# A change to a kernel

A Trainium2 kernel in raw Bass. Each change is traced through the code before it is run; then its result is given, and at the end why.

## The inputs

The reference program's inputs, by name, type and shape:

~~~text
x: float32 [3125, 256]
src: int32 [100000]
dst: int32 [100000]
edge_attr_128: float32 [100000, 128]
edge_weight: float32 [100000]
edge_weight_n2: float32 [100000]
L0_gnn_W1: float32 [256, 256]
L0_gnn_W2: float32 [256, 256]
L1_gnn_Wn: float32 [256, 256]
L1_gnn_bn: float32 [256]
L1_gnn_We: float32 [256, 128]
L1_gnn_be: float32 [256]
L1_gnn_attn: float32 [1, 1, 256]
L2_gnn_gamma: float32 [256]
L2_gnn_beta: float32 [256]
L2_gnn_W_in: float32 [256, 256]
L2_gnn_b_in: float32 [256]
L2_gnn_W_out: float32 [256, 256]
L2_gnn_b_out: float32 [256]
L2_gnn_W_x2i: float32 [512, 512]
L2_gnn_b_x2i: float32 [512]
L2_gnn_W_h2h: float32 [256, 512]
L3_gnn_W_conv: float32 [256, 128]
L3_gnn_b_conv: float32 [128]
L3_gnn_W_lin: float32 [128, 64]
L3_gnn_b_lin: float32 [64]
L3_gnn_W_dec1: float32 [64, 128]
L3_gnn_b_dec1: float32 [128]
L3_gnn_W_dec2: float32 [128, 256]
L3_gnn_b_dec2: float32 [256]
~~~

## The kernel

This version passes the check below. Parts that the changes do not touch are left out, as marked.

~~~python
import concourse.bass as bass
from concourse import mybir
from contextlib import ExitStack
fp32 = mybir.dt.float32
bf16 = mybir.dt.bfloat16
i32 = mybir.dt.int32
ALU = mybir.AluOpType
ACT = mybir.ActivationFunctionType
AX = mybir.AxisListType
ds = bass.ds
N = 3125
E = 100000
D = 256
DE = 128
P = 125
NB = N // P
EC = E // P
L = 128
# ... lines 19 to 23 left out
NC = (E + BUCKETS * L) // L + (G - 1) * NB
# ... lines 25 to 71 left out
    def sb(self, name, shape, dt=fp32):
        return self.ctx.enter_context(self.nc.sbuf_tensor(f"{self.tag}_{name}", shape, dt))
# ... lines 74 to 115 left out
class Ring:
    def __init__(self, s, parts):
        self.parts = parts
        self.buf = s.sb("ring", [L, RING, len(parts), G * P], bf16)
        self.landed = [s.sem(f"landed{r}") for r in range(RING)]
        self.arrived = s.sem("arrived")
    def on_sp(self, sp, k, read):
        hot = k["hot"]
        def load(g, j):
            for n, part in enumerate(self.parts):
                sp.dma_start(self.buf[:, j % RING, n, :], hot[ds(g, 1), :, part, :].rearrange("o p n -> (o p) n")
                             ).then_inc(self.landed[j % RING], 16)
# ... lines 128 to 130 left out
        sp.wait_ge(self.landed[0], n)
        sp.sem_inc(self.arrived, 1)
        with sp.Fori(0, turns_of(sp, k)) as i:
            for j in range(RING):
                g = RING * i + j
                sp.wait_ge(self.landed[(j + 1) % RING], n * (i + (j + 1) // RING) + n)
# ... lines 137 to 141 left out
        for j in range(RING - 1):
            sp.wait_ge(self.landed[j], n * turns + n)
# ... lines 144 to 150 left out
def phase_count(nc, k, src, dst, w_in, w_out, we, be, attn, A, B, X):
    ctx = ExitStack()
    with ctx:
# ... lines 154 to 184 left out
        with nc.Block() as block:
# ... lines 186 to 230 left out
            def _(dve):
# ... lines 232 to 277 left out
                chain(v.tensor_scalar(nch[:, :], tot[:, :], (L - 1) / 2.0, 1.0 / L, ALU.add, ALU.mult))
# ... lines 279 to 294 left out
                chain(v.tensor_scalar(f["base"][:, :], first[:, :], float(L), -float(L * MID), ALU.mult, ALU.add))
# ... lines 296 to 348 left out
def phase_front(nc, k, edge_attr, A, X):
    ctx = ExitStack()
    with ctx:
# ... lines 352 to 356 left out
        T = X[:, :, :].rearrange("p b n -> p (b n)")[:, 0:2 * NB * P].rearrange("p (h s q) -> p h s q", h=2, s=NB)
# ... lines 358 to 369 left out
        pick_d, hist = b.sb("pick_d", [L, NB, NB], bf16), b.sb("hist", [NB, P])
        ring = b.sb("ring", [L, RING, 2, G * P], bf16)
# ... lines 372 to 397 left out
        with nc.Block() as block:
# ... lines 399 to 435 left out
            def _(dve):
# ... lines 437 to 460 left out
                def pick(chain, i, u):
                    g = 4 * i + u
                    for t in range(2):
                        half = slice(C // 2 * t, C // 2 * t + C // 2)
# ... lines 465 to 471 left out
                def place(chain, i, u):
# ... lines 473 to 476 left out
                    chain(v.tensor_scalar(chk[:, :], spot[:, :], (P - L + 1) / 2.0, 1.0 / L, ALU.add, ALU.mult))
                    chain(v.tensor_scalar(chk[:, :], chk[:, :], MAGIC, None, ALU.add))
                    chain(v.tensor_scalar(chk[:, :], chk[:, :], -MAGIC, None, ALU.add))
                    chain(v.scalar_tensor_tensor(spot[:, :], chk[:, :], -float(L), spot[:, :], ALU.mult, ALU.add))
# ... lines 481 to 528 left out
                chain(v.tensor_tensor(pick_d[:, :, :], io25[:, :].unsqueeze(2).to_broadcast([L, NB, NB]),
                                      io25[:, :].unsqueeze(1).to_broadcast([L, NB, NB]), ALU.is_equal))
# ... lines 531 to 549 left out
                chain(v.tensor_scalar(rq, row_at, -float(NB // 2), 1.0 / NB, ALU.add, ALU.mult))
                chain(v.tensor_scalar(rq, rq, MAGIC, None, ALU.add))
                chain(v.tensor_scalar(rq, rq, -MAGIC, None, ALU.add))
                chain(v.scalar_tensor_tensor(row_at, rq, -float(NB), row_at, ALU.mult, ALU.add))
                chain(v.tensor_scalar(k["tile_at"][:, :], row_at, float(TS), None, ALU.mult))
                chain(v.tensor_scalar(k["parts_at"][SRC][:, :], row_at, 3.0, None, ALU.mult))
                dve.wait_ge(rowed, 5)
                chain(v.tensor_copy(f["need_at"][:, :], pN[0:1, 0:NGA]))
                dve.sem_inc(tabled, 1)
                with dve.Fori(0, turns_of(dve, k) + 1) as i:
                    for j in range(RING):
                        g = RING * i + j
                        dve.wait_ge(used, g + 1)
                        dve.wait_ge(saved[j], 16 * i + 16)
                        dve.wait_ge(fetched[j], 16 * i + 16)
                        for c in range(G):
                            for field in (SRC, DST):
                                ins = v.tensor_scalar(ring[:, j, field, c * P:(c + 1) * P], k["iota_bf"][:, :],
                                                      word(k, G * g + c, field), None, ALU.is_equal)
                        ins.then_inc(hots, 1)
                dve.wait_ge(tallied, 1)
                v.tensor_reduce(hist[:, :], pD.rearrange("b (c q) -> b q c", c=4), AX.X, ALU.add).then_inc(tallied, 1)
                dve.wait_ge(tallied, 3)
                v.tensor_scalar(deg[:, :], pH[0:P, 0:NB], 1.0, None, ALU.add).then_inc(shifted, 1)
                dve.wait_ge(rooted, 1)
                v.reciprocal(k["dinv"][:, :], root[:, :]).then_inc(rooted, 1)
                dve.wait_ge(rooted, 2)
            @block.scalar
            def _(act):
                def high(i, u):
                    g, h = 4 * i + u, u % 2
                    act.wait_ge(counted, g + 1 + HEAD)
                    act.wait_ge(looked, 2 * g - 2 + HEAD)
                    nc.scalar.copy(theirs[0:NB, h, :, P:P + NB], pC[h].rearrange("b (c s) -> b c s", s=NB)).then_inc(highs, 1)
                def low(i, u):
                    g, h = 4 * i + u, u % 2
                    act.wait_ge(negated, g + 1 + HEAD)
                    nc.scalar.copy(theirs[0:NB, h, :, P + NB:W2], pC[h].rearrange("b (c s) -> b c s", s=NB)).then_inc(lows, 1)
                def rank(i, u, t):
                    g = 4 * i + u
                    act.wait_ge(picked, 2 * g + t + 1 + HEAD)
                    act.wait_ge(placed, g - 3 - u % 2 + HEAD)
                    for c in range(C // 2):
                        ins = nc.scalar.activation(pL[t][:, c, 0:P], pL[t][:, c, 0:P], ACT.Sign,
                                                   accum_out=order[:, u, C // 2 * t + c:C // 2 * t + c + 1])
                    ins.then_inc(ranked, 1)
                def put_logit(i, u):
                    g = 4 * i + u
                    act.wait_ge(dotted, g + 1 + HEAD)
                    nc.scalar.activation(stage[:, ds(g * C, C), EDGE], dot[:, u, :], ACT.Identity, bias=f["becol"][:, :]
                                         ).then_inc(staged, 1)
                def turn(i, first):
                    for u in range(4):
                        high(i, u)
                        if not (first and u < 2):
                            rank(i - (u < 2), (u - 2) % 4, 1)
                            put_logit(i - (u < 2), (u - 2) % 4)
                        low(i, u)
                        if not (first and u < 1):
                            rank(i - (u < 1), (u - 1) % 4, 0)
                for sem in (highs, lows, ranked, staged):
                    act.sem_inc(sem, HEAD)
                turn(0, True)
                with act.Fori(1, TURNS) as i:
                    turn(i, False)
                rank(TURNS - 1, 2, 1)
                put_logit(TURNS - 1, 2)
                rank(TURNS - 1, 3, 0)
                rank(TURNS - 1, 3, 1)
                put_logit(TURNS - 1, 3)
                act.wait_ge(tabled, 1)
                for sem in stored:
                    act.sem_inc(sem, 16)
                with act.Fori(0, NB // 5) as i:
                    for j in range(5):
                        d = 5 * i + j
                        g1 = act.value_load(k["group_start"][0:1, ds(d + 1, 1)], min_val=1, max_val=NG)
                        act.wait_ge(used, g1 + RING)
                        act.wait_ge(stored[j % 2], 16 * (i * len(range(j % 2, 5, 2)) + j // 2) + 16)
                        for t0, t1 in ((0, 16), (16, NB)):
                            nc.scalar.copy(T[:, j % 2, t0:t1, :], tiles_of(ps)[:, t0:t1, 0:P]).then_inc(moved, 1)
                        act.wait_ge(moved, 2 * d + 2)
                        act.dma_start(k["counts"][ds(d, 1)].rearrange("o p n -> (o p) n"),
                                      T[:, j % 2, :, :].rearrange("p s q -> p (s q)")).then_inc(stored[j % 2], 16)
                act.wait_ge(shifted, 1)
                nc.scalar.activation(root[:, :], deg[:, :], ACT.Sqrt).then_inc(rooted, 1)
                act.wait_ge(stored[0], 16 + 16 * 15)
                act.wait_ge(stored[1], 16 + 16 * 10)
            @block.tensor
            def _(pe):
                t_ = nc.tensor
                def carry(i, u):
                    g, h = 4 * i + u, u % 2
                    pe.wait_ge(lows, g + HEAD)
                    pe.sem_inc(carried, 1)
                    for t in range(2):
                        part = theirs[0:NB, 1 - h, C, P + NB * t:P + NB * t + NB]
                        ins = t_.matmul(pC[h], eye[:, :], part.unsqueeze(1).to_broadcast([NB, C + 1, NB]), start=False, stop=False,
                                        skip_group_check=True)
                    ins.then_inc(counted, 1)
                def count(i, u):
                    g, h = 4 * i + u, u % 2
                    pe.wait_ge(lows, g - 1 + HEAD)
                    pe.wait_ge(cols_hot, g + 1 + HEAD)
                    t_.matmul(pC[h][:, 0:1], k["zeros_bf"][0:P, 0:NB], k["zeros_bf"][0:P, 0:1], start=True, stop=False,
                              skip_group_check=True)
                    for c in range(C):
                        t_.matmul(pC[h][:, NB * (c + 1):NB * (C + 1)], ohd[:, u, c, :],
                                  ohs[:, u, c, :].unsqueeze(1).to_broadcast([P, C - c, NB]), start=False, stop=False,
                                  skip_group_check=True)
                def negate(i, u):
                    g, h = 4 * i + u, u % 2
                    pe.wait_ge(highs, g + 1 + HEAD)
                    pe.sem_inc(carried, 1)
                    t_.matmul(pC[h], minus[:, :], theirs[0:NB, h, :, P:P + NB], start=False, stop=False,
                              skip_group_check=True).then_inc(negated, 1)
                def look(i, u):
                    g, h = 4 * i + u, u % 2
                    pe.wait_ge(rows_hot, g + 1 + HEAD)
                    pe.wait_ge(lows, g + 1 + HEAD)
                    for t in range(2):
                        pe.wait_ge(ranked, 2 * g - 1 + t + HEAD)
                        for c in range(C // 2):
                            n = C // 2 * t + c
                            ins = t_.matmul(pL[t][:, c, 0:W2], mine[:, h, n, :], theirs[:, h, n, :], start=True, stop=True)
                        ins.then_inc(looked, 1)
                def turn(i, first, last):
                    for u in range(4):
                        carry(i, u)
                        if not (last and u == 3):
                            count(i + (u + 1) // 4, (u + 1) % 4)
                        negate(i, u)
                        if not (first and u == 0):
                            look(i - (u == 0), (u - 1) % 4)
                for sem in (counted, negated, looked):
                    pe.sem_inc(sem, HEAD)
                for q in range(5):
                    ins = t_.matmul(pF[0:P, 0:5], f["shift"][:, NB * (4 - q):NB * (9 - q)], f["first"][:, 5 * q:5 * q + 5],
                                    start=(q == 0), stop=(q == 4))
                ins.then_inc(firsts, 1)
                pe.wait_ge(based, 1)
                count(0, 0)
                turn(0, True, False)
                with pe.Fori(1, TURNS - 1) as i:
                    turn(i, False, False)
                turn(TURNS - 1, False, True)
                look(TURNS - 1, 3)
                pe.wait_ge(listed, 1)
                for h in range(4):
                    w = NCA // 4
                    if h >= 2:
                        pe.wait_ge(packed, h - 1)
                    t_.matmul(pR[0:1, h % 2, 0:w], k["ones"][0:P, 0:1], acc[:, h * w:(h + 1) * w], start=True, stop=True
                              ).then_inc(rowed, 1)
                pe.wait_ge(needed, 1)
                t_.matmul(pN[0:1, 0:NGA], f["last"][:, :], begun[:, :], start=True, stop=True).then_inc(rowed, 1)
                pe.wait_ge(tabled, 1)
                pe.sem_inc(used, RING)
                at = Offsets(pe, b, "at", k["tile_at"], (NB - 1) * TS)
                at.load(0)
                zero_tiles(nc, k, ps, 0, 8)
                with pe.Fori(0, NB // 5) as i:
                    for j in range(5):
                        d = 5 * i + j
                        g0, g1 = group_range(pe, k, d)
# ... lines 715 to 754 left out
def phase_lookup(nc, k, tag, part, values, per_turn, finish, prepare=None):
    ctx = ExitStack()
    with ctx:
# ... lines 758 to 761 left out
        ident_bf = s.sb("ident_bf", [L, L], bf16)
        turned = s.sb("turned", [P, 2, G * L], bf16)
        pt = s.ps("pt", [128, 2, G * L])
        pz = s.ps("pz", [128, 2, 512])
        z = s.sb("z", [L, 2, 2 * G])
# ... lines 767 to 771 left out
        with nc.Block() as block:
# ... lines 773 to 776 left out
            def _(pe):
                t_ = nc.tensor
                def turn(g, j):
                    pe.wait_ge(ring.arrived, g + 1)
                    pe.wait_ge(copied, g + 1)
                    for c in range(G):
                        ins = t_.matmul(pt[0:P, j % 2, L * c:L * c + L], ring.buf[:, j, 0, c * P:(c + 1) * P], ident_bf[:, :],
                                        start=True, stop=True)
                    ins.then_inc(flipped, 1)
                def look(i, g, j):
# ... lines 787 to 791 left out
                    for c in range(G):
# ... lines 793 to 795 left out
                        ins = t_.matmul(pz[0:L, j // 2, o:o + 3], turned[:, j % 2, L * c:L * c + L], v3f[:, ds(four[c % 4], 3)],
# ... lines 797 to 822 left out
            def _(dve):
# ... lines 824 to 836 left out
                with dve.Fori(0, turns_of(dve, k)) as i:
                    for h in range(2):
# ... lines 839 to 841 left out
                        chain(v.tensor_reduce(z[:, h, :], pz[0:L, h, 0:6 * G].rearrange("p (c t) -> p c t", t=3), AX.X, ALU.add))
# ... lines 843 to 846 left out
def phase_greatest(nc, k, logit, negated, scratch):
    ctx = ExitStack()
    with ctx:
        s = Scope(nc, ctx, "max")
        ring = Ring(s, (DST,))
        far = s.sb("far", [L, 2, G * P], bf16)
        floor = s.sb("floor", [L, G * P])
        top8 = s.sb("top8", [L, 2, G * P])
        tops = s.sb("tops", [L, NB, P])
        ps = s.ps("ps", [128, 4096])
        greatest, diag, ones = s.sb("greatest", [P, NB]), scratch[:, :, 0:P], s.sb("ones", [P, L])
# ... lines 858 to 861 left out
        with nc.Block() as block:
# ... lines 863 to 866 left out
            def _(dve):
# ... lines 868 to 893 left out
                v.tensor_reduce(greatest[:, :], ps[0:P, 0:NB * L].rearrange("p (b l) -> p b l", l=L), AX.X, ALU.max).then_inc(ended, 1)
# ... lines 895 to 899 left out
                v.tensor_copy(negated, ps[:, 0:NB * L].rearrange("p (b l) -> p b l", l=L)[:, :, 0:P]).then_inc(ended, 1)
# ... lines 901 to 916 left out
            def _(pe):
                pe.wait_ge(joined, NB)
                for b in range(NB):
                    ins = nc.tensor.transpose(ps[0:P, L * b:L * b + L], tops[:, b, :], k["ident"][:, :])
# ... lines 921 to 923 left out
                for b in range(NB):
                    ins = nc.tensor.matmul(ps[:, L * b:L * b + P], ones[:, :], diag[:, b, :], start=True, stop=True)
# ... lines 926 to 963 left out
def phase_gemm(nc, k, tag, X, weights, width, rows, chained, epilogue, fetch=None):
    KC = D // 128
    ctx = ExitStack()
    with ctx:
        s = Scope(nc, ctx, tag)
        xt = s.sb("xt", [128, 2, KC, P])
        w = s.sb("w", [128, KC, width])
        tiles = {name: s.sb(name, [P, vec.shape[-1]]) for name, vec in rows.items()}
        pt = s.ps("pt", [128, 2, 512])
        po = s.ps("po", [128, 2, 512])
# ... lines 974 to 977 left out
        with nc.Block() as block:
# ... lines 979 to 995 left out
            def _(pe):
# ... lines 997 to 1002 left out
                def multiply(d, h):
                    copied.after(pe, d)
                    finished.freed(pe, d)
                    for t in range(KC):
                        ins = t_.matmul(po[0:P, h, 0:width], xt[:, h, t, :], w[:, t, :], start=(t == 0), stop=(t == KC - 1))
# ... lines 1008 to 1019 left out
            def _(dve):
                dve.wait_ge(ready, n_ready)
                finished.begin(dve)
                def step(d, h, n):
                    chain = Chain(dve, chain_sem, d * chained)
                    multiplied.after(dve, d)
                    epilogue(dve, chain, d, po[0:P, h, :], tiles)
# ... lines 1027 to 1030 left out
PIECES = 5
PB = NB // PIECES
LOOK = 2 * PIECES
class Linear:
    KC = D // 128
    def __init__(self, nc, s, k, x, rowed, weights, rows, chained, finish):
# ... lines 1037 to 1041 left out
        self.pt, self.po = s.ps("pt", [128, 2, 512]), s.ps("pl", [128, 2, 512])
# ... lines 1043 to 1052 left out
    def pe(self, pe, q, d, h, n):
# ... lines 1054 to 1060 left out
        if q == 3:
# ... lines 1062 to 1064 left out
            for t in range(self.KC):
                ins = t_.matmul(self.po[0:P, h, 0:D], self.xt[:, h, t, :], self.w[:, t, :], start=(t == 0), stop=(t == self.KC - 1))
# ... lines 1067 to 1077 left out
    def dve(self, dve, d, h, n):
        chain = Chain(dve, self.chain_sem, d * self.chained)
        self.multiplied.after(dve, d)
        self.finish(dve, chain, d, self.po[0:P, h, :], self.tiles)
# ... lines 1082 to 1085 left out
class Decoder:
    CHAINED = 2 + RowNorm.CHAINED
    def __init__(self, nc, s, k, x, rowed, X, a, out):
        self.nc, self.k, self.x, self.rowed, self.X, self.a, self.out = nc, k, x, rowed, X, a, out
        self.H0, self.H1 = a["L3_gnn_W_lin"].shape
        H0, H1 = self.H0, self.H1
        self.ht, self.zt, self.dt = s.sb("ht", [H0, 2, P]), s.sb("zt", [H1, 2, P]), s.sb("dt", [H0, 2, P])
        self.wl, self.w1, self.w2 = s.sb("wl", [H0, H1]), s.sb("w1", [H1, H0]), s.sb("w2", [H0, D])
        self.bl, self.b1, self.b2 = s.sb("bl", [H1, 1]), s.sb("b1", [H0, 1]), s.sb("b2", [P, D])
        self.r, self.y = s.sb("r", [P, 2, D]), s.sb("y", [P, 2, D])
        self.pt, self.pz, self.pd = (s.ps(n, [128, 512]) for n in ("pt", "pz", "pd"))
        self.po = s.ps("pl", [128, 2, 512])
        self.nm = RowNorm(s)
        self.tiles = {"bc": s.sb("bc", [P, DE])}
        self.ready, self.chain_sem = s.sem("ready"), s.sem("lchain")
        self.turned, self.copied, self.lined, self.z_ready, self.decoded, self.d_ready = (
            Count(s, n) for n in ("turned", "copied", "lined", "z_ready", "decoded", "d_ready"))
        self.multiplied, self.finished = (Count(s, n, 2) for n in ("multiplied", "finished"))
        self.stored = [s.sem(f"stored{h}") for h in range(2)]
    def load(self, sp):
        a = self.a
        sp.dma_start(self.wl[:, :], a["L3_gnn_W_lin"]).then_inc(self.ready, 16)
        sp.dma_start(self.w1[:, :], a["L3_gnn_W_dec1"]).then_inc(self.ready, 16)
        sp.dma_start(self.w2[:, :], a["L3_gnn_W_dec2"]).then_inc(self.ready, 16)
        sp.dma_start(self.bl[:, :], a["L3_gnn_b_lin"].unsqueeze(1)).then_inc(self.ready, 16)
        sp.dma_start(self.b1[:, :], a["L3_gnn_b_dec1"].unsqueeze(1)).then_inc(self.ready, 16)
        load_rows(sp, [(self.b2, a["L3_gnn_b_dec2"]), (self.tiles["bc"], a["L3_gnn_b_conv"])], self.ready)
    def pe_begin(self, pe):
        self.multiplied.begin(pe)
    def pe(self, pe, q, d, h, n):
        t_ = self.nc.tensor
        if q == 0:
            self.rowed.after(pe, d)
            t_.transpose(self.pt[:, 0:P], self.x[:, h, :], self.k["ident"][0:P, 0:P]).then_inc(self.turned.sem, 1)
        if q == 1:
            pe.wait_ge(self.ready, 16 * 7)
            self.copied.after(pe, d)
            t_.matmul(self.pz[0:self.H1, 0:P], self.wl[:, :], self.ht[:, h, :], start=True, stop=True).then_inc(self.lined.sem, 1)
        if q == 2:
            self.z_ready.after(pe, d)
            t_.matmul(self.pd[0:self.H0, 0:P], self.w1[:, :], self.zt[:, h, :], start=True, stop=True).then_inc(self.decoded.sem, 1)
        if q == 3:
            self.d_ready.after(pe, d)
            self.finished.freed(pe, d)
            t_.matmul(self.po[0:P, h, 0:D], self.dt[:, h, :], self.w2[:, :], start=True, stop=True).then_inc(self.multiplied.sem, 1)
    def act_begin(self, act):
        act.wait_ge(self.ready, 16 * 7)
    def act(self, act, d, h, n):
        sc = self.nc.scalar
        self.turned.after(act, d)
        sc.copy(self.ht[:, h, :], self.pt[:, 0:P]).then_inc(self.copied.sem, 1)
        self.lined.after(act, d)
        sc.activation(self.zt[:, h, :], self.pz[0:self.H1, 0:P], ACT.Identity, bias=self.bl[:, :]).then_inc(self.z_ready.sem, 1)
        self.decoded.after(act, d)
        self.multiplied.freed(act, d)
        sc.activation(self.dt[:, h, :], self.pd[0:self.H0, 0:P], ACT.Relu, bias=self.b1[:, :]).then_inc(self.d_ready.sem, 1)
        self.nm.on_act(self.nc, act, d, h)
    def dve_begin(self, dve):
        dve.wait_ge(self.ready, 16 * 7)
        self.finished.begin(dve)
    def dve(self, dve, d, h, n):
        v = self.nc.vector
        chain = Chain(dve, self.chain_sem, d * self.CHAINED)
        self.multiplied.after(dve, d)
        chain(v.tensor_tensor(self.r[:, h, :], self.po[0:P, h, 0:D], self.b2[:, :], ALU.add))
        chain(v.tensor_tensor(self.r[:, h, :], self.r[:, h, :], row(self.X, d)[:, 0:D], ALU.add))
        dve.wait_ge(self.stored[h], 16 * n + 16)
        self.nm.on_dve(self.nc, dve, chain, d, h, self.r[:, h, :], self.y[:, h, :])
        assert chain.n == self.CHAINED
        dve.sem_inc(self.finished.sem, 1)
    def pool(self, pool):
        def step(d, h, n):
            pool.wait_ge(self.finished.sem, d + 3)
            pool.dma_start(self.out[ds(d, 1)].rearrange("o p n -> (o p) n"), self.y[:, h, :]).then_inc(self.stored[h], 16)
        for h, sem in enumerate(self.stored):
            pool.dma_start(self.k["spare"][6 + h:7 + h, :], self.k["ones"][0:1, :]).then_inc(sem, 16)
        blocks_of(pool, step)
        pool.wait_ge(self.stored[0], 16 * 14)
        pool.wait_ge(self.stored[1], 16 * 13)
def phase_conv(nc, k, tag, H, width, chained, make_row, make_tail):
    ctx = ExitStack()
    with ctx:
        s = Scope(nc, ctx, tag)
        T = s.sb("T", [P, LOOK, PB * P])
        x = s.sb("x", [P, 2, width])
        tmp = s.sb("tmp", [P, 2, width])
        po = s.ps("po", [128, 2, 512])
        landed = [s.sem(f"landed{f}") for f in range(LOOK)]
        used, chain_sem = s.sem("used"), s.sem("chain")
        rowed = Count(s, "rowed", 2)
        row_of, on_act = make_row(s)
        tail = make_tail(s, x, rowed)
        with nc.Block() as block:
# ... lines 1179 to 1186 stand in the diff
                for q in range(PIECES):
                    piece(1, q)
                for d in range(2, NB):
                    for q in range(PIECES):
                        sp.wait_ge(used, PIECES * (d - 2) + q + 1)
                        piece(d, q)
            @block.tensor
            def _(pe):
# ... lines 1195 to 1201 stand in the diff
                                                   stop=(q == PIECES - 1 and t == PB - 1))
                        ins.then_inc(used, 1)
                        if not isinstance(d, int) or d > 0:
                            tail.pe(pe, q, d - 1, 1 - h, n - 1 + h)
                tail.pe_begin(pe)
                blocks_of(pe, step)
                for q in range(PIECES):
                    tail.pe(pe, q, NB - 1, (NB - 1) % 2, NB // 2)
            @block.scalar
            def _(act):
                def step(d, h, n):
                    if not isinstance(d, int) or d > 0:
                        tail.act(act, d - 1, 1 - h, n - 1 + h)
                    if on_act:
                        on_act(act, d, h, x, rowed)
                tail.act_begin(act)
                blocks_of(act, step)
                tail.act(act, NB - 1, (NB - 1) % 2, NB // 2)
            @block.vector
            def _(dve):
                def step(d, h, n):
                    if not isinstance(d, int) or d > 0:
                        tail.dve(dve, d - 1, 1 - h, n - 1 + h)
                    chain = Chain(dve, chain_sem, d * chained)
                    dve.wait_ge(used, PIECES * d + PIECES)
                    chain(nc.vector.tensor_tensor(tmp[:, h, :], po[0:P, h, 0:width], row(H, d)[:, 0:width], ALU.add))
                    row_of(dve, chain, d, h, tmp[:, h, :], x[:, h, :], tail.tiles)
                    assert chain.n == chained, (tag, chain.n)
                    dve.sem_inc(rowed.sem, 1)
                rowed.begin(dve)
                tail.dve_begin(dve)
                blocks_of(dve, step)
                tail.dve(dve, NB - 1, (NB - 1) % 2, NB // 2)
            @block.gpsimd
            def _(pool):
                tail.pool(pool)
        clear_semaphores(nc, s)
def phase_weighted(nc, k, tag, by_dst, H, width, weight, make, attention=None, scratch=None):
    ctx = ExitStack()
    with ctx:
        s = Scope(nc, ctx, tag)
        ring = Ring(s, (SRC, DST))
        lf, rf = (SRC, DST) if by_dst else (DST, SRC)
        left, right = s.sb("left", [L, PARTS, W, P]), s.sb("right", [L, PARTS, W, P])
        T = [scratch[:, :, h * P:h * P + P] if scratch is not None else s.sb(f"T{h}", [P, NB, P]) for h in range(2)]
        ps = s.ps("ps", [128, 4096])
        moved, last_moved = s.sem("moved"), s.sem("last_moved")
        left_ready, right_ready, used = (s.steps(n, PARTS, PARTS, head=1) for n in ("left", "right", "used"))
        half = 12 if by_dst else 16
        summed, read = (s.sem("summed"), s.sem("read")) if by_dst else (None, None)
        pairs = -(-NB // 2)
        multiplied, added = (None, None) if by_dst else (s.steps("multiplied", 2, pairs), s.steps("added", 2, pairs))
        product = (lambda h, n=width: ps[0:P, 3584 - 512 * (h % 2):3584 - 512 * (h % 2) + n])
        s.read = read
        hooks = make(s)
        if attention:
            logit, negated = attention
            far, power = s.sb("far", [L, 2, G * P], bf16), s.sb("power", [L, PARTS, W, P])
            measured, powered = s.sem("measured"), s.steps("powered", PARTS, PARTS, head=1)
        rights_read = measured if attention else right_ready.sem(PARTS - 1)
        def blocks(eng, step):
            for d in range(3):
                step(d, d % 2, min(d, 2))
            with eng.Fori(0, (NB - 3) // 2) as i:
                for j in range(2):
                    step(2 * i + 3 + j, (j + 1) % 2, 2)
        def tiles_full(eng, g1):
            for f in range(PARTS):
                used.freed(eng, g1, f)
        def tiles_free(eng, d, n):
            if n == 2 and by_dst:
                eng.wait_ge(summed, d - 1)
            elif n == 2:
                for h in range(2):
                    multiplied.freed(eng, d - 1, h)
        with nc.Block() as block:
            @block.sync
            def _(sp):
                ring.on_sp(sp, k, [left_ready.sem(PARTS - 1), rights_read])
            @block.tensor
            def _(pe):
                t_ = nc.tensor
                def multiply(d, h, after_last):
                    if by_dst:
# ... lines 1286 to 1288 left out
                        for q in range(NB):
                            ins = t_.matmul(product(0), T[h][:, q, :], H[:, q, 0:width], start=(q == 0), stop=(q == NB - 1))
# ... lines 1291 to 1293 left out
                    for r in range(pairs):
# ... lines 1295 to 1298 left out
                        for q in range(2 * r, min(2 * r + 2, NB)):
                            ins = t_.matmul(product(r, 2 * D)[:, q % 2 * D:q % 2 * D + D], T[h][:, q, :],
                                            row(H, d)[:, 0:width], start=True, stop=True)
# ... lines 1302 to 1327 left out
            def _(act):
# ... lines 1329 to 1341 left out
                def step(d, h, n):
# ... lines 1343 to 1350 left out
                    nc.scalar.copy(T[h][:, 0:half, :], tiles_of(ps)[:, 0:half, 0:P]).then_inc(moved, 1)
# ... lines 1352 to 1363 left out
            def _(dve):
# ... lines 1365 to 1387 left out
                def weigh(g):
                    r = dve.snap(g % RING, min_val=0, max_val=RING - 1)
                    dve.wait_ge(ring.arrived, g + 1)
                    for f in range(PARTS):
                        used.freed(dve, g, f)
                        v.tensor_tensor(right[:, f, :, :], ring.slot(r, rf, W * f, W * f + W).rearrange("p (c n) -> p c n", n=P),
                                        weight(G * g + W * f, W).unsqueeze(2).to_broadcast([L, W, P]), ALU.mult
                                        ).then_inc(right_ready.sem(f), 1)
                def step(d, h, n):
# ... lines 1397 to 1401 left out
                    if by_dst:
                        v.tensor_copy(T[h][:, half:NB, :], tiles_of(ps)[:, half:NB, 0:P]).then_inc(moved, 1)
# ... lines 1404 to 1406 left out
                    v.tensor_copy(T[h][:, NB - 1, :], tiles_of(ps)[:, NB - 1, 0:P]).then_inc(last_moved, 1)
                    v.tensor_copy(T[h][:, half:NB - 1, :], tiles_of(ps)[:, half:NB - 1, 0:P]).then_inc(moved, 1)
# ... lines 1409 to 1466 left out
def phase_gated_in(nc, k, H):
    def make(s):
        y = s.sb("y", [P, D])
        stored = s.sem("stored")
        def pool(pool):
            with pool.Fori(0, NB) as d:
                pool.wait_ge(s.read, d + 1)
                pool.dma_start(k["cat"][ds(d, 1), :, 0:D].rearrange("o p n -> (o p) n"), y[:, :]).then_inc(stored, 16)
# ... lines 1475 to 1489 left out
def phase_attention(nc, k, H, X, scratch):
    with ExitStack() as ctx:
        s = Scope(nc, ctx, "soft")
        logit = s.sb("logit", [L, NCA])
        negated = s.sb("negated", [L, NB, P])
# ... lines 1495 to 1504 left out
def phase_batch_norm(nc, k, X, Hn, Q, gamma, beta):
    PART = NB // 5
    ctx = ExitStack()
    with ctx:
# ... lines 1509 to 1514 left out
        parts = [slice(PART * f, PART * f + PART) for f in range(5)]
        with nc.Block() as block:
            @block.sync
            def _(sp):
                load_rows(sp, [(gm, gamma), (bt, beta)], loaded)
                for f, part in enumerate(parts):
                    sp.wait_ge(done, f + 1)
                    sp.dma_start(k["cat"][part, :, D:2 * D].rearrange("b p n -> p b n"), Hn[:, part, 0:D]).then_inc(stored, 16)
# ... lines 1523 to 1559 left out
def phase_gates(nc, k, X, a_out, w_x2i, b_x2i, w_h2h, w_conv, out):
    KC, LAG = 3 * D // 128, 2
    ctx = ExitStack()
    with ctx:
# ... lines 1564 to 1571 left out
        pt, po = s.ps("pt", [128, 2, 1024]), s.ps("po", [128, 2, 512])
        py, pw = s.ps("py", [128, 512]), s.ps("pw", [128, 512])
# ... lines 1574 to 1587 left out
        with nc.Block() as block:
            @block.sync
            def _(sp):
                def fetch(f):
                    part = slice(5 * f, 5 * f + 5)
                    sp.dma_start(a_in[:, part, :], k["cat"][part, :, 0:D].rearrange("b p n -> p b n")).then_inc(fetched[f], 16)
                    sp.dma_start(Hn[:, part, :], k["cat"][part, :, D:2 * D].rearrange("b p n -> p b n")).then_inc(fetched[f], 16)
# ... lines 1595 to 1602 left out
            def _(pe):
# ... lines 1604 to 1612 left out
                def multiply(d):
                    copied.after(pe, d)
                    biased.freed(pe, d)
                    for t in range(KC):
                        ins = t_.matmul(po[0:P, d % 2, :], xt[:, d % 2, t, :], w[:, t, :], start=(t == 0), stop=(t == KC - 1))
# ... lines 1618 to 1646 left out
            def _(act):
                def copy(d, h):
                    turned.after(act, d)
                    multiplied.freed(act, d)
                    nc.scalar.copy(xt[:, h, :, :], pt[:, h, 0:KC * 128].rearrange("p (t q) -> p t q", q=128)[:, :, 0:P]
                                   ).then_inc(copied.sem, 1)
                def copy_y(d, h):
                    y_turned.after(act, d)
                    nc.scalar.copy(yt[:, h, :, :], py[:, 0:256].rearrange("p (t q) -> p t q", q=128)[:, :, 0:P]
                                   ).then_inc(y_copied.sem, 1)
                def step(d, h, last, lag):
                    if lag:
                        copy_y(d - LAG, h)
                    if last != NB - 1:
                        copy(d + 1, 1 - h)
                    biased.after(act, d)
                    finished.freed(act, d)
                    nc.scalar.activation(gate[:, h, 0:D], pre[:, h, 0:D], ACT.Tanh, scale=0.5)
                    nc.scalar.activation(gate[:, h, D:2 * D], pre[:, h, D:2 * D], ACT.Tanh).then_inc(gated.sem, 1)
                    nm.on_act(nc, act, d, h)
                for c in (copied, gated):
                    c.begin(act)
                copy(0, 0)
                lagged(act, step)
                for d in range(NB - LAG, NB):
                    copy_y(d, d % 2)
            @block.vector
            def _(dve):
                v = nc.vector
                def scale_y(d):
                    y_multiplied.after(dve, d)
                    v.tensor_scalar(row(out, d)[:, 0:DE], pw[0:P, 0:DE], k["dinv"][:, ds(d, 1)], None, ALU.mult
                                    ).then_inc(y_scaled.sem, 1)
                def step(d, h, last, lag):
                    chain = Chain(dve, chain_sem, d * PER)
                    if lag:
                        scale_y(d - LAG)
                    multiplied.after(dve, d)
                    gated.freed(dve, d)
                    chain(v.tensor_tensor(pre[:, h, :], po[0:P, h, :], bias[:, :], ALU.add))
                    dve.sem_inc(biased.sem, 1)
                    gated.after(dve, d)
                    new = gate[:, h, D:2 * D]
                    chain(v.tensor_tensor(r[:, h, :], row(Hn, d), new, ALU.subtract))
                    chain(v.scalar_tensor_tensor(r[:, h, :], gate[:, h, 0:D], 1.0, r[:, h, :], ALU.add, ALU.mult))
                    chain(v.scalar_tensor_tensor(r[:, h, :], r[:, h, :], 0.5, new, ALU.mult, ALU.add))
                    chain(v.tensor_tensor(r[:, h, :], r[:, h, :], row(X, d), ALU.add))
                    nm.on_dve(nc, dve, chain, d, h, r[:, h, :], row(X, d))
                    assert chain.n == PER
                    dve.sem_inc(finished.sem, 1)
                dve.wait_ge(ready, 64)
                for c in (biased, finished):
                    c.begin(dve)
                lagged(dve, step)
                for d in range(NB - LAG, NB):
                    scale_y(d)
        clear_semaphores(nc, s)
def ones_column(nc, A):
    with ExitStack() as ctx:
        s = Scope(nc, ctx, "one")
        with nc.Block() as block:
            @block.vector
            def _(dve):
                nc.vector.memset(A[:, :, D:D + 1], 1.0)
def build_program(nc, a, out):
    ctx = ExitStack()
    with ctx:
        s = Scope(nc, ctx, "all")
        def dram(name, shape):
            return nc.dram_tensor(name, shape, fp32).ap()
        X, A, B = s.sb("X", [P, NB, D]), s.sb("A", [P, NB, D + 1]), s.sb("B", [P, NB, D])
        columns = (lambda q: A[:, :, :].rearrange("p b n -> p (b n)")[:, EC * q:EC * q + EC])
        k = {
            "iota": s.sb("iota", [128, P]), "iota_bf": s.sb("iota_bf", [128, P], bf16),
            "ones": s.sb("ones", [128, P]), "zeros_bf": s.sb("zeros_bf", [128, 512], bf16),
            "ident": s.sb("ident", [128, 128]),
            "group_start": s.sb("group_start", [1, 32], i32), "tile_at": s.sb("tile_at", [1, NCA], i32),
            "parts_at": {SRC: s.sb("parts_at", [1, NCA], i32)},
            "dinv": s.sb("dinv", [P, NB]), "hs": s.sb("hs", [P, NB]),
            "hot": nc.dram_tensor("hot", [NGA, L, 2, G * P], bf16).ap(), "slots": dram("slots", [L, NCA, F]),
            "dblk_rows": nc.dram_tensor("dblk_rows", [GP, C * P], bf16).ap(),
            "sblk_rows": nc.dram_tensor("sblk_rows", [GP, C * P], bf16).ap(),
            "counts": dram("counts", [NB, P, NB * P]), "cat": dram("cat", [NB, P, 2 * D]),
            "edges": s.sb("edges", [L, NCA, F]), "spare": dram("spare", [8, P]), "sent": [s.sem(f"sent{h}") for h in range(2)],
        }
        x0 = a["x"].rearrange("(b p) n -> b p n", p=P)
        v = nc.vector
        with ExitStack() as fronts:
            f = Scope(nc, fronts, "ord")
            k["front"] = {"dblk": columns(0), "sblk": columns(1),
                          "stage": B[:, :, :].rearrange("p b (c f) -> p (b c) f", f=F),
                          "iop": f.sb("iop", [128, 1]), "gp1": f.sb("gp1", [128, 1]), "io25": f.sb("io25", [128, NB]),
                          "shift": f.sb("shift", [NB, 9 * NB]), "ioc": f.sb("ioc", [128, NCA]),
                          "base": f.sb("base", [NB, NB]), "first": f.sb("first", [NB, NB]), "grp": f.sb("grp", [NB, 1]),
                          "g0": f.sb("g0", [NB, 1]), "last": f.sb("last", [NB, 1]), "need_at": f.sb("need_at", [1, NGA], i32),
                          "vrow": f.sb("vrow", [P, DE]), "becol": f.sb("becol", [P, 1])}
            phase_count(nc, k, a["src"], a["dst"], a["edge_weight"], a["edge_weight_n2"],
                        a["L1_gnn_We"], a["L1_gnn_be"], a["L1_gnn_attn"], A, B, X)
            phase_front(nc, k, a["edge_attr_128"], A, X)
        def scaled_to(out, width):
            def epilogue(dve, chain, d, po, tiles):
                chain(v.tensor_scalar(row(out, d)[:, 0:width], po[:, 0:width], k["dinv"][:, ds(d, 1)], None, ALU.mult))
            return epilogue
        def hidden(s):
            def on_row(dve, chain, d, h, t, x, tiles):
                chain(v.tensor_scalar(x, t, k["dinv"][:, ds(d, 1)], 0.0, ALU.mult, ALU.max))
            return on_row, None
        def normed(s):
            nm = RowNorm(s)
            def on_row(dve, chain, d, h, t, x, tiles):
                chain(v.scalar_tensor_tensor(t, t, k["dinv"][:, ds(d, 1)], row(X, d), ALU.mult, ALU.add))
                nm.on_dve(nc, dve, chain, d, h, t, x)
            def on_act(act, d, h, x, rowed):
                nm.on_act(nc, act, d, h)
                rowed.after(act, d)
                nc.scalar.copy(row(X, d), x[:, h, :])
            return on_row, on_act
        def with_logit(dve, chain, d, po, tiles):
            chain(v.tensor_tensor(row(A, d)[:, 0:D], po[:, 0:D], tiles["bn"][:, :], ALU.add))
            chain(v.scalar_tensor_tensor(po[:, 0:D], row(A, d)[:, 0:D], 1.0, tiles["attn"][:, :], ALU.mult, ALU.mult,
                                         accum_out=k["hs"][:, ds(d, 1)]))
        phase_gemm(nc, k, "w1", X, [(a["L0_gnn_W1"], 0, D)], D, {}, 1, scaled_to(A, D), fetch=x0)
        phase_conv(nc, k, "c1", A, D, 2, hidden, lambda s, x, rowed: Linear(
            nc, s, k, x, rowed, a["L0_gnn_W2"], {}, 1, scaled_to(B, D)))
        phase_conv(nc, k, "c2", B, D, 2 + RowNorm.CHAINED, normed, lambda s, x, rowed: Linear(
            nc, s, k, x, rowed, a["L1_gnn_WnT"],
            {"bn": a["L1_gnn_bn"], "attn": a["L1_gnn_attn"].rearrange("o h n -> (o h n)")}, 2, with_logit))
        ones_column(nc, A)
        phase_attention(nc, k, A, X, B)
        phase_batch_norm(nc, k, X, A, B, a["L2_gnn_gamma"], a["L2_gnn_beta"])
        def biased(dve, chain, d, po, tiles):
            chain(v.tensor_tensor(row(B, d), po[:, 0:D], tiles["bi"][:, :], ALU.add))
            chain(v.tensor_tensor(row(A, d)[:, 0:D], po[:, D:2 * D], tiles["bo"][:, :], ALU.add))
        phase_gemm(nc, k, "wio", A, [(a["L2_gnn_W_in"], 0, D), (a["L2_gnn_W_out"], D, D)], 2 * D,
                   {"bi": a["L2_gnn_b_in"], "bo": a["L2_gnn_b_out"]}, 2, biased)
        phase_gated_in(nc, k, B)
        phase_gated_out(nc, k, A, B)
        phase_gates(nc, k, X, B, a["L2_gnn_W_x2i"], a["L2_gnn_b_x2i"], a["L2_gnn_W_h2h"], a["L3_gnn_W_conv"], A)
        def relued(s):
            def on_row(dve, chain, d, h, t, x, tiles):
                chain(v.scalar_tensor_tensor(t, t, k["dinv"][:, ds(d, 1)], tiles["bc"][:, :], ALU.mult, ALU.add))
                chain(v.tensor_scalar(x, t, 0.0, None, ALU.max))
            return on_row, None
        phase_conv(nc, k, "c3", A, DE, 3, relued, lambda s, x, rowed: Decoder(
            nc, s, k, x, rowed, X, a, out.rearrange("(b p) n -> b p n", p=P)))
_INS = ['x', 'src', 'dst', 'edge_attr_128', 'edge_weight', 'edge_weight_n2', 'L0_gnn_W1', 'L0_gnn_W2', 'L1_gnn_Wn',
        'L1_gnn_bn', 'L1_gnn_We', 'L1_gnn_be', 'L1_gnn_attn', 'L2_gnn_gamma', 'L2_gnn_beta', 'L2_gnn_W_in', 'L2_gnn_b_in',
        'L2_gnn_W_out', 'L2_gnn_b_out', 'L2_gnn_W_x2i', 'L2_gnn_b_x2i', 'L2_gnn_W_h2h', 'L3_gnn_W_conv', 'L3_gnn_b_conv',
        'L3_gnn_W_lin', 'L3_gnn_b_lin', 'L3_gnn_W_dec1', 'L3_gnn_b_dec1', 'L3_gnn_W_dec2', 'L3_gnn_b_dec2']
def kernel(**inputs):
    import numpy as _np
    import concourse.bacc as _bacc
    from concourse import mybir as _mybir
    from concourse.bass_utils import run_bass_kernel_spmd as _run
    nc = _bacc.Bacc("TRN2", target_bir_lowering=False, num_devices=1)
    arrays, args = {}, {}
    for name in _INS:
        a = _np.asarray(inputs[name])
        if name == 'L1_gnn_Wn':
            name, a = 'L1_gnn_WnT', a.T
        a = _np.ascontiguousarray(a)
        arrays[f"in_{name}_dram"] = a
        args[name] = nc.dram_tensor(f"in_{name}_dram", a.shape, _mybir.dt.from_np(a.dtype), kind="ExternalInput").ap()
    out = nc.dram_tensor("out_0_dram", (N, D), _mybir.dt.float32, kind="ExternalOutput").ap()
    build_program(nc, args, out)
    r = _run(nc, [arrays], core_ids=[0])
    return r.results[0]["out_0_dram"]
~~~

## The check

Each version is built for the chip and then run in the instruction-level simulator with its race detector on. The run must end, and the outputs must be finite and agree with the reference within bounds. A version can fail by a data race, a semaphore race, a deadlock, NaN or inf, wrong values, a read of memory that it has not written, or a refusal by the build. The simulator fills memory that was never written with NaN and refuses most reads of bytes that still belong to an earlier tile.

## Change 1, to the kernel above

~~~diff
--- before.py
+++ after.py
@@ -1179,8 +1179,9 @@
             @block.sync
             def _(sp):
                 def piece(d, q):
-                    sp.dma_start(T[:, PIECES * (d % 2) + q, :], k["counts"][d, :, q * PB * P:(q + 1) * PB * P]
-                                 ).then_inc(landed[PIECES * (d % 2) + q], 16)
+                    for rows_of in (slice(0, 112), slice(112, P)):
+                        sp.dma_start(T[rows_of, PIECES * (d % 2) + q, :], k["counts"][d, rows_of, q * PB * P:(q + 1) * PB * P]
+                                     ).then_inc(landed[PIECES * (d % 2) + q], 16)
                 for q in range(PIECES):
                     piece(0, q)
                 tail.load(sp)
@@ -1195,7 +1196,7 @@
                 def step(d, h, n):
                     rowed.freed(pe, d)
                     for q in range(PIECES):
-                        pe.wait_ge(landed[PIECES * h + q], 16 * n + 16)
+                        pe.wait_ge(landed[PIECES * h + q], 32 * n + 32)
                         for t in range(PB):
                             ins = nc.tensor.matmul(po[0:P, h, 0:width], T[:, PIECES * h + q, t * P:(t + 1) * P],
                                                    H[:, PB * q + t, 0:width], start=(q == 0 and t == 0),
~~~

### Trace

1. Diff, in order.
   - Hunk 1, `piece(d, q)` on the sync queue in `phase_conv`: the single DMA into `T[:, PIECES * (d % 2) + q, :]` becomes two, over rows `slice(0, 112)` and `slice(112, P)`. Each adds 16 to the same `landed[PIECES * (d % 2) + q]`.
   - Hunk 2, the tensor engine's `step`: the wait on `landed[PIECES * h + q]` goes from `16 * n + 16` to `32 * n + 32`.
   - No PSUM tile, allocation or semaphore is added.

2. Coverage and shapes. `T` is `[P, LOOK, PB * P]`, which is [125, 10, 625] in fp32. The slices are rows 0..111 and 112..124, so 112 + 13 = 125 with no gap or overlap. The source `k["counts"][d, rows_of, q * PB * P:(q + 1) * PB * P]` is [112, 625] and then [13, 625], equal to the destination shapes. The column range ends at 5·625 = 3125 = NB·P for q = 4, so it stays in bounds. `d` is a Python integer at all three `piece` calls, so the plain index is legal.

3. Is a DMA starting at partition 112 legal? The quadrant starts belong to compute operands. Here dim 0 still steps one row and carries the partitions, which is what the Trainium skill's DMA page asks for. Each row is one contiguous run of 2500 bytes. The engine count k becomes 16 for 112 rows and 13 for 13 rows, against 5 for 125 rows before. Descriptor counts per engine are tiny, far below 65,535. The form is legal.

4. Can the new wait be met early, with two DMAs in flight on one semaphore? The Trainium skill's DMA page warns that a wait for a partial count can be filled by the early engine completions of the other transfer. First trip, d = 0, q = 0: slot 0 receives 16 + 16 = 32, and the wait is `32 * 0 + 32` = 32. That is the whole total of both DMAs, so neither can be missing any of its increments.

5. Could the next occupant's increments reach the count first? Slot 0 is refilled by `piece(2, 0)` after `sp.wait_ge(used, PIECES * (d - 2) + q + 1)` = 1. `used` reaches 1 only at `ins.then_inc(used, 1)`, the last matmul of the d = 0, q = 0 group, which follows the wait for 32. So at the refill the semaphore stands at exactly 32, and only the two DMAs of one piece are outstanding on it.

6. Multiplier of n, by hand. d = 1 uses slots 5..9 with h = 1, n = 0: the wait is 32, and the DMAs give 32. Middle trip d = 13, h = 1: earlier visits to that half are d = 1, 3, 5, 7, 9, 11, so n = 6 and the wait is 224. Increments through d = 13 are 7·32 = 224. Last, d = 24, h = 0: thirteen visits give 416, and n = 12 gives 416. The body of `blocks_of` is not printed, but the closing call passes `NB // 2` = 12 with d = 24, and the old wait 16n + 16 needed n to be the visit count. Doubling both sides preserves the match.

7. Is the overwrite ordered for both halves? The `used` wait stands before `piece(d, q)`, and both `dma_start` lines follow it on the sync queue, so neither is issued before the wait is met. Matmuls complete in program order, so the `used` increment on the group's last one covers all five reads of the slot. For d = 13, q = 2 the threshold is 5·11 + 3 = 58, the third piece of d = 11, which is the previous occupant of slot 7. That is the right reader.

8. Deadlock? Ten pieces go out without waits (d = 0 and 1), with `tail.load(sp)` between them. The load's own totals, such as `16 * 7` in `Decoder`, sit on `ready` and not on `landed`. Twenty DMAs instead of ten add no wait. Every tensor wait has its 32 increments from DMAs already issued, or issued once an earlier `used` value arrives. No cycle forms.

9. Other readers of `landed`: the list is local to `phase_conv`, and its printed body has only the one wait. The final waits reach 416 on slots 0..4 and 384 on slots 5..9, all increments made, so `clear_semaphores(nc, s)` finds none in flight. All three calls, c1, c2 and c3, share this code and change together.

10. Weighing: no fault was found in bytes, counts or order. The riskiest new access is the 13-row DMA sharing a semaphore with the 112-row one. `pe.wait_ge(landed[PIECES * h + q], 32 * n + 32)` closes it, with the `used` wait keeping the next pair out. The forecast is a pass.

Verdict before the run: it passes the check (chance of passing: 95 in 100).

### Result

The version passed the check. It also gave the right result on a Trainium2 chip.

## Why change 1 passed

A near version produced NaN or inf:

~~~text
NonfiniteError: counts has 1875 nan elements, 2.34375%
~~~

From that version to this one:

~~~diff
--- before.py
+++ after.py
@@ -630,5 +630,5 @@
                             nc.scalar.copy(T[:, j % 2, t0:t1, :], tiles_of(ps)[:, t0:t1, 0:P]).then_inc(moved, 1)
                         act.wait_ge(moved, 2 * d + 2)
-                        act.dma_start(k["counts"][ds(d, 1), 0:P, :].rearrange("o p n -> (o p) n"),
+                        act.dma_start(k["counts"][ds(d, 1)].rearrange("o p n -> (o p) n"),
                                       T[:, j % 2, :, :].rearrange("p s q -> p (s q)")).then_inc(stored[j % 2], 16)
                 act.wait_ge(shifted, 1)
@@ -1167,5 +1167,5 @@
     with ctx:
         s = Scope(nc, ctx, tag)
-        T = s.sb("T", [L, LOOK, PB * P])
+        T = s.sb("T", [P, LOOK, PB * P])
         x = s.sb("x", [P, 2, width])
         tmp = s.sb("tmp", [P, 2, width])
@@ -1180,6 +1180,7 @@
             def _(sp):
                 def piece(d, q):
-                    sp.dma_start(T[:, PIECES * (d % 2) + q, :], k["counts"][d, :, q * PB * P:(q + 1) * PB * P]
-                                 ).then_inc(landed[PIECES * (d % 2) + q], 16)
+                    for rows_of in (slice(0, 112), slice(112, P)):
+                        sp.dma_start(T[rows_of, PIECES * (d % 2) + q, :], k["counts"][d, rows_of, q * PB * P:(q + 1) * PB * P]
+                                     ).then_inc(landed[PIECES * (d % 2) + q], 16)
                 for q in range(PIECES):
                     piece(0, q)
@@ -1196,7 +1197,7 @@
                     rowed.freed(pe, d)
                     for q in range(PIECES):
-                        pe.wait_ge(landed[PIECES * h + q], 16 * n + 16)
+                        pe.wait_ge(landed[PIECES * h + q], 32 * n + 32)
                         for t in range(PB):
-                            ins = nc.tensor.matmul(po[0:P, h, 0:width], T[0:P, PIECES * h + q, t * P:(t + 1) * P],
+                            ins = nc.tensor.matmul(po[0:P, h, 0:width], T[:, PIECES * h + q, t * P:(t + 1) * P],
                                                    H[:, PB * q + t, 0:width], start=(q == 0 and t == 0),
                                                    stop=(q == PIECES - 1 and t == PB - 1))
@@ -1727,5 +1728,5 @@
             "dblk_rows": nc.dram_tensor("dblk_rows", [GP, C * P], bf16).ap(),
             "sblk_rows": nc.dram_tensor("sblk_rows", [GP, C * P], bf16).ap(),
-            "counts": dram("counts", [NB, L, NB * P]), "cat": dram("cat", [NB, P, 2 * D]),
+            "counts": dram("counts", [NB, P, NB * P]), "cat": dram("cat", [NB, P, 2 * D]),
             "edges": s.sb("edges", [L, NCA, F]), "spare": dram("spare", [8, P]), "sent": [s.sem(f"sent{h}") for h in range(2)],
         }
~~~

Splitting a row load could leave rows of `T` unloaded, read rows of `counts` nobody wrote, or let the tensor engine start after one half. The slices hold 112 and 13 rows, exactly the P = 125 rows of `T` and of `"counts": dram("counts", [NB, P, NB * P])`. `phase_front` stores all of them with `k["counts"][ds(d, 1)]`, 25 blocks, and ends on `act.wait_ge(stored[0], 16 + 16 * 15)` and `act.wait_ge(stored[1], 16 + 16 * 10)`. The wait `32 * n + 32` is the full sum of both loads, as the Trainium skill's DMA page requires.

The near version's run shows an unwritten source. It declares `counts` with L = 128 rows, stores only `0:P`, and loads every row through `k["counts"][d, :, q * PB * P:(q + 1) * PB * P]` into a `T` of L rows. Rows 125 to 127 stay unwritten: 3 · 625 = 1875 elements of 128 · 625 = 80000, or 2.34375%, the message's figures. The deciding rule is the check's: memory never written holds NaN, and the message names `counts`.

The trace in hindsight. Steps 4 and 5 decided it: 32 is the whole total of one piece, and the `used` wait keeps the next pair off the semaphore. Recounted, k of 16, 13 and 5, the waits 224, 416 and 384, and the threshold 58 agree with the code. Step 6 rested on `blocks_of`, whose body is left out, and inferred n from the closing call; the pass settles that for the simulator and the chip run gave the right result. Step 2 compared source and destination shapes but did not ask who writes the rows of `counts`, which is where the near version broke; the printed store closes it.

To carry over. When a DRAM-to-SBUF load is split or padded by rows, check that every source row read was stored earlier. With two DMAs on one semaphore, check that the wait equals their full sum and that no later load can add to it first.
